# A change to a kernel

A Trainium2 kernel in raw Bass. Each change is traced through the code before it is run; then its result is given, and at the end why.

## The inputs

The reference program's inputs, by name, type and shape:

~~~text
x: float32 [3125, 256]
src: int32 [50000]
dst: int32 [50000]
edge_attr_16: float32 [50000, 16]
edge_type_3: int32 [50000]
node_type_6: int32 [3125]
L0_gnn_Wk: float32 [6, 256, 256]
L0_gnn_bk: float32 [6, 256]
L0_gnn_Wq: float32 [6, 256, 256]
L0_gnn_bq: float32 [6, 256]
L0_gnn_Wv: float32 [6, 256, 256]
L0_gnn_bv: float32 [6, 256]
L0_gnn_relation_pri: float32 [3, 8]
L0_gnn_Wa: float32 [3, 32, 32]
L0_gnn_Wm: float32 [3, 32, 32]
L0_gnn_ln_g: float32 [256]
L0_gnn_ln_b: float32 [256]
L0_mix_Wqkv: float32 [768, 256]
L0_mix_ln1_g: float32 [256]
L0_mix_ln1_b: float32 [256]
L0_mix_W1: float32 [256, 256]
L0_mix_b1: float32 [256]
L0_mix_W2: float32 [256, 256]
L0_mix_b2: float32 [256]
L0_mix_ln2_g: float32 [256]
L0_mix_ln2_b: float32 [256]
L0_ffn_attention_mask: float32 [8, 1, 1, 128]
L0_ffn_wr: float32 [256, 1]
L0_ffn_br: float32 [1]
L0_ffn_w1: float32 [256, 1024]
L0_ffn_b1: float32 [1024]
L0_ffn_w2: float32 [1024, 256]
L0_ffn_b2: float32 [256]
~~~

## The kernel

This version passes the check below. Parts that the changes do not touch are left out, as marked.

~~~python
from contextlib import ExitStack
import numpy as np
import concourse.bass as bass
import concourse.mybir as mybir
F32 = mybir.dt.float32
I32 = mybir.dt.int32
BF16 = mybir.dt.bfloat16
ALU = mybir.AluOpType
ACT = mybir.ActivationFunctionType
AX = mybir.AxisListType.X
RMAX = bass.bass_isa.ReduceOp.max
ds = bass.ds
P = 128
N, D = 3125, 256
C = D // P
H, DK = 8, 32
NTY, ETY = 6, 3
TH = ETY * H
NT = -(-N // P)
NP = NT * P
LAST = N - (NT - 1) * P
NS = (N + NTY * (P - 1)) // P
E = 50000
EG = 4
BT = 2 * EG
NB = -(-E // (P * BT))
ET = NB * BT
NG = ET // EG
NHG = 2 * NG
RING = 6
QRING = 4
WN = 21
KW = WN * ETY
NPASS = -(-N // (2 * WN))
ERAW = -(-ET // P)
UN, CG = 6, 3
NU = -(-NG // UN)
NCK = -(-NG // CG)
RW = 2 * WN
CR = CG * RW
HW = NHG // 2
# ... lines 42 to 48 stand in the diff
EPS_LN, EPS_ATTN = 1e-5, 1e-6
# ... lines 50 to 56 stand in the diff
    def scratch(name, shape, dt=F32):
        return nc.dram_tensor(name, shape, dt, kind="Internal").ap()
    kv_d = scratch("kv_scratch", (NP + NS * P, 2 * D))
    q_d = scratch("q_scratch", (NP + NS * P, ETY * D))
    xn_d = scratch("xn_scratch", (NP, D))
    mix_d = scratch("mix_scratch", (NP, D))
    agg_d = scratch("agg_scratch", (AR, D))
    v_d = scratch("edge_v_scratch", (NB, P, BT * D))
    x_d = a["x"]
    q_rows = q_d.rearrange("n (t d) -> (n t) d", d=D)
    with ExitStack() as ctx:
        def sb(name, shape, dt=F32):
            return ctx.enter_context(nc.sbuf_tensor(name, shape, dt))
        class Arena:
            def __init__(self, name, size):
                self.t, self.size, self.at = sb(name, [P, size]), size, 0
            def reset(self, at=0):
                self.at = at
            def take(self, *shape):
                n = int(np.prod(shape))
                v = self.t[:, self.at:self.at + n]
                self.at += n
                assert self.at <= self.size, self.at
                if len(shape) == 2:
                    return v.rearrange("p (a b) -> p a b", b=shape[1])
                if len(shape) == 3:
                    return v.rearrange("p (a b c) -> p a b c", b=shape[1], c=shape[2])
                if len(shape) == 4:
                    return v.rearrange("p (a b c d) -> p a b c d", b=shape[1], c=shape[2], d=shape[3])
                return v
        ident = sb("ident", [P, P])
        identb = sb("identb", [P, P], BF16)
        ones = sb("ones", [P, P])
        wqT = sb("wqT", [P, C, D])
        w1T = sb("w1T", [P, C, D])
        w2T = sb("w2T", [P, C, D])
        vec_names = ["L0_gnn_ln_g", "L0_gnn_ln_b", "L0_mix_ln2_g", "L0_mix_ln2_b", "L0_mix_b2", "L0_ffn_b2",
                     "L0_mix_ln1_g", "L0_mix_ln1_b"]
        vecs = {n: sb("v_" + n, [P, D]) for n in vec_names}
        wr = sb("wr", [P, D])
# ... lines 97 to 116 left out
        w_all = sb("w_all", [P, NT])
# ... lines 118 to 120 left out
        big = Arena("big", NG * C * 2 * KW + RING * EG * 2 * D)
        edge = Arena("edge", 7808)
        rows_1 = big.take(NT, D + 1)
        rows = rows_1[:, :, 0:D]
# ... lines 125 to 272 left out
        ga, xn = big.take(GR, D), big.take(GR, D)
        gb = big.take(3, D)
        x3 = big.take(XR, D)
        xo2 = big.take(D)
        fh = big.take(2, FJ, GT * P)
        sm3, mv3, rs3 = big.take(3, 6), big.take(3, 2), big.take(3, 2)
        sm4, mv4, rs4 = big.take(3, 6), big.take(3, 2), big.take(3, 2)
# ... lines 280 to 340 left out
        def at_least(eng, event, count):
            if count > 0:
                eng.wait_ge(event, count)
# ... lines 344 to 351 left out
        def type_marks(c, dve, in_t, tmp):
            for t in range(ETY):
                c(dve.scalar_tensor_tensor(tmp, typf[:, :], float(t), in_t, ALU.is_equal, ALU.mult))
                c(dve.tensor_scalar(mask3[:, :, t], tmp, 1.0, -BIG, ALU.subtract, ALU.mult))
# ... lines 356 to 371 left out
        xn_done, T_ps, cols_done, k_ps, min_done, exp_done, kf_done, acc_done = (
            sem(n) for n in ("xn", "xT_ps", "cols", "k_ps", "kmin", "kexp", "kf", "acc"))
# ... lines 374 to 388 left out
        with nc.Block() as block:
            @block.sync
            def _(sp):
# ... lines 392 to 397 left out
                for j in range(5):
                    n = 5 if j < 4 else 4
                    sp.dma_start(rows[:, 5 * j:5 * j + n, :],
# ... lines 401 to 403 left out
                sp.dma_start(rows[0:LAST, NT - 1, :], x_d[(NT - 1) * P:N, :]).then_inc(s_x, 16)
# ... lines 405 to 426 left out
                for name in mix_vecs:
                    sp.dma_start(vecs[name][:, :], a[name].rearrange("(r d) -> r d", r=1).to_broadcast([P, D])
# ... lines 429 to 441 left out
                for t in range(ETY):
                    sp.dma_start(q_d[N:NP, t * D:(t + 1) * D], rows[LAST:P, NT - 1, :]).then_inc(s_padst, 16)
# ... lines 444 to 449 left out
                def keep_mix(t):
# ... lines 451 to 453 left out
                    if t.t == 2:
                        for name in late_vecs:
                            sp.dma_start(vecs[name][:, :], a[name].rearrange("(r d) -> r d", r=1).to_broadcast([P, D])
                                         ).then_inc(s_late, 16)
                        sp.dma_start(wr[:, :], a["L0_ffn_wr"].rearrange("(r d) o -> r (d o)", r=1).to_broadcast([P, D])
# ... lines 459 to 469 left out
            def _(pool):
# ... lines 471 to 474 left out
                pool.memset(rows[:, NT - 1, :], 0.0).then_inc(s_clear, 1)
# ... lines 476 to 558 left out
                def gained(t):
                    if t is None:
                        return
                    if t.t == 0:
                        pool.wait_ge(s_pri, 1)
                    seen(pool, m_xh, t)
                    seen(pool, m_c, t.at(-3))
                    pool.tensor_tensor(x1g[:, t.t % 3, :], xh[:, t.k, :], vecs["L0_mix_ln1_g"][:, :], ALU.mult).then_inc(m_xg, 1)
# ... lines 567 to 570 left out
                for s in range(NS + 1):
                    t, m = Tile(s // 2, s % 2, NS), Tile(s // 2, s % 2, NT)
                    roots(m.at(-5), m_c, m_r2, 1)
                    gained(m.at(-2))
# ... lines 575 to 582 left out
            def _(act):
                def normalise(t):
# ... lines 585 to 588 left out
                    act.activation(rows[:, t, :], rows[:, t, :], ACT.Identity, bias=nmr_all[:, t:t + 1],
                                   scale=rstd_all[:, t:t + 1]).then_inc(xn_done, 1)
                def store_rows(t):
                    if t >= 0 and t % 5 == 4:
                        act.wait_ge(xn_done, t + 1)
                        act.dma_start(xn_d[(t - 4) * P:(t + 1) * P, :].rearrange("(t p) d -> p t d", p=P),
                                      rows[:, t - 4:t + 1, :]).then_inc(s_xnst, 16)
# ... lines 596 to 601 left out
                for t in range(NT):
                    front(t + 1)
                    act.wait_ge(k_ps, t + 1)
                    at_least(act, exp_done, t - 1)
                    act.activation(kmin[:, t % 2, :], ps[2 + t % 2][:, 0:D], ACT.Relu, scale=-1.0).then_inc(min_done, 1)
                    at_least(act, kf_done, t - 1)
# ... lines 608 to 694 left out
            def _(pe):
# ... lines 696 to 702 left out
                def front(t):
# ... lines 704 to 706 left out
                    at_least(pe, cols_done, t - 1)
                    for ch in range(C):
                        ins = pe.transpose(ps[t % 2][:, ch * P:(ch + 1) * P], rows[:, t, ch * P:(ch + 1) * P], ident[:, :])
# ... lines 710 to 719 left out
                def turn_edges(j, turn):
                    pe.wait_ge(s_rawf, 1)
                    at_least(pe, s_edge, turn)
# ... lines 723 to 728 left out
                for t in range(NT):
# ... lines 730 to 732 left out
                    at_least(pe, kf_done, t - 1)
# ... lines 734 to 878 left out
            def _(dve):
# ... lines 880 to 890 left out
                v3 = "p (y t) -> p y t"
                dve.tensor_copy(before_ty, ps[7][:, 0:NTY * NT].rearrange(v3, y=NTY))
                dve.tensor_copy(total_ty, ps[7][:, 256:256 + NTY * NT].rearrange(v3, y=NTY))
                c(dve.tensor_copy(scan[0], ps[7][:, 256:256 + NTY * NT].rearrange(v3, y=NTY)))
                def statistics(part):
                    first, end = PARTS[part], PARTS[part + 1]
                    for t in range(first, end):
# ... lines 898 to 901 left out
                        ins = dve.bn_stats(stats[:, t, :], rows[:, t, :])
                    c(ins)
                    for t in range(first, end):
                        ins = dve.bn_aggr(mv_all[:, t, :], stats[:, t, :])
                    ins.then_inc(s_var, 1)
                def front(part):
                    dve.wait_ge(s_rstd, part + 1)
                    for t in range(PARTS[part], PARTS[part + 1]):
                        dve.tensor_scalar(rows[:, t, :], rows[:, t, :], mv_all[:, t, 0:1], rstd_all[:, t:t + 1],
                                          ALU.subtract, ALU.mult).then_inc(xn_done, 1)
                statistics(0)
                step, at = 1, 0
                while step < NT:
                    dve.tensor_copy(scan[1 - at][:, :, 0:step], scan[at][:, :, 0:step])
                    c(dve.tensor_tensor(scan[1 - at][:, :, step:NT], scan[at][:, :, step:NT], scan[at][:, :, 0:NT - step],
                                        ALU.add))
                    step, at = 2 * step, 1 - at
# ... lines 919 to 926 left out
                def positions():
                    c(dve.tensor_tensor(before_ty, before_ty, scan[at], ALU.add))
                    c(dve.tensor_tensor(before_ty, before_ty, total_ty, ALU.subtract))
# ... lines 930 to 960 left out
                def distances():
                    c(dve.tensor_tensor(halves(rel), halves(dstf[:, :]),
                                        base0.rearrange("p (g k) -> p g k", k=1).to_broadcast([P, NHG, 2]), ALU.subtract))
                    c(dve.memset(next0, -BIG))
                    c(dve.tensor_tensor(next0[:, 0:NHG - 1], base0[:, 1:NHG], base0[:, 0:NHG - 1], ALU.subtract))
# ... lines 966 to 969 left out
                def outside():
                    c(dve.tensor_tensor(rel, valid[:, :], inw, ALU.subtract))
# ... lines 972 to 985 left out
                def scaled_blocks():
                    dve.wait_ge(s_bias, 16 * N_BIAS)
                    dve.wait_ge(s_bd, 16 * (P // DK) * 2)
                    c(dve.tensor_tensor(vecs["L0_mix_ln2_b"][:, :], vecs["L0_mix_ln2_b"][:, :], vecs["L0_gnn_ln_b"][:, :],
                                        ALU.add))
                    c(dve.tensor_tensor(vecs["L0_mix_b2"][:, :], vecs["L0_mix_b2"][:, :], vecs["L0_mix_ln1_b"][:, :], ALU.add))
# ... lines 992 to 1001 left out
                for t in range(NT):
                    at_least(dve, acc_done, t - 1)
# ... lines 1004 to 1089 left out
                def attend(t):
# ... lines 1091 to 1102 left out
                    cm(dve.tensor_tensor(tx[:, t.k, :], tx[:, t.k, :], rows[:, t.t, :], ALU.add))
                    cm(dve.bn_stats(sts[:, t.k, :], tx[:, t.k, :]))
                    dve.bn_aggr(mvs[:, t.k, :], sts[:, t.k, :]).then_inc(m_tx, 1)
                def residual(t):
# ... lines 1107 to 1112 left out
                    cm(dve.tensor_tensor(x2m[:, t.k, :], x2m[:, t.k, :], vecs["L0_mix_b2"][:, :], ALU.add))
                    cm(dve.bn_stats(sts[:, 2 + t.k, :], x2m[:, t.k, :]))
                    dve.bn_aggr(mvs[:, 2 + t.k, :], sts[:, 2 + t.k, :]).then_inc(m_c, 1)
                def finish(t):
# ... lines 1117 to 1119 left out
                    cm(dve.scalar_tensor_tensor(x2m[:, t.k, :], x2m[:, t.k, :], mvs[:, 2 + t.k, 0:1], vecs["L0_mix_ln2_g"][:, :],
                                                ALU.subtract, ALU.mult))
                    seen(dve, m_xin, t, 16)
                    cm(dve.tensor_tensor(xr[:, t.k, :], xr[:, t.k, :], vecs["L0_mix_ln2_b"][:, :], ALU.add))
# ... lines 1124 to 1168 left out
            def _(sp):
                def q_window(g):
                    s, u = g % QRING, g // QRING
                    at_least(sp, qd, g - QRING + 1)
# ... lines 1173 to 1192 left out
            def _(pool):
                def rows_of(g):
                    s = g % RING
                    at_least(pool, yd, g - RING + 1)
# ... lines 1197 to 1238 left out
            def _(act):
                def distances(g):
# ... lines 1241 to 1244 left out
                    at_least(act, qd, g - 1)
                    act.wait_ge(ab, g + 1)
                    act.activation(ohT[:, g % 2, :], dist, ACT.Relu, bias=ones[:, 0:1], scale=-1.0).then_inc(oh, 1)
                def onehots(g):
# ... lines 1249 to 1253 left out
                    at_least(act, oc, g)
# ... lines 1255 to 1259 left out
                    at_least(act, yd, g - RING + 1)
# ... lines 1261 to 1263 left out
                def exponentials(b):
# ... lines 1265 to 1267 left out
                    at_least(act, zz, b - 1)
                    at_least(act, ws, b - 1)
# ... lines 1270 to 1309 left out
            def _(pe):
                def spread_keys(g):
                    if not in_range(g):
                        return
                    at_least(pe, oh, g)
# ... lines 1315 to 1320 left out
                def target_rows(g):
# ... lines 1322 to 1326 left out
                    at_least(pe, pr, g - 1)
# ... lines 1328 to 1333 left out
                def window_sums(g):
# ... lines 1335 to 1338 left out
                    at_least(pe, ue, g)
# ... lines 1340 to 1360 left out
                def turn_maxima(b):
# ... lines 1362 to 1364 left out
                    at_least(pe, mr, b)
                    pe.transpose(ps[1][:, 0:P], mx[:, b % 2, :], ident[:, :]).then_inc(mT, 1)
                def spread_maxima(b):
# ... lines 1368 to 1370 left out
                    at_least(pe, sbt, b)
# ... lines 1372 to 1409 left out
            def _(dve):
# ... lines 1411 to 1429 left out
                def mark(b):
# ... lines 1431 to 1433 left out
                    at_least(dve, exd, b - 1)
# ... lines 1435 to 1438 left out
                def maxima(b):
# ... lines 1440 to 1442 left out
                    at_least(dve, mT, b - 1)
# ... lines 1444 to 1450 left out
                def subtract(b):
# ... lines 1452 to 1455 left out
                    dve.tensor_tensor(v, v, mB_ps.rearrange("p (k j) -> p k j", k=1).to_broadcast([P, BT, TH]), ALU.subtract
# ... lines 1457 to 1481 left out
                for b in range(NB + 2):
# ... lines 1483 to 1487 left out
                    subtract(b - 1)
# ... lines 1489 to 1496 left out
                with dve.If(n > 1):
# ... lines 1498 to 1522 left out
                    dve.tensor_tensor(fb_s3, fb_s3, mB_ps.rearrange("p (e j) -> p e j", e=1).to_broadcast([P, ET, TH]),
                                      ALU.subtract).then_inc(fb_f1, 1)
# ... lines 1525 to 1539 left out
                    with dve.Fori(0, NPASS) as r:
                        for hg in range(2):
                            cw.turn(2 * r + hg, 9)
                            cw(dve.tensor_scalar(fb_f, dstf[:, :], fb_off, None, ALU.subtract))
# ... lines 1544 to 1567 left out
                            settle(dve)
        new_stage()
        vc, pc = sem("vector_step"), sem("pool_step")
        s_mneg, s_fexp, s_fz, s_fac, s_fsp, s_fspc = (sem(n) for n in (
            "maxima_negated", "factors_exp", "totals_ps", "factors", "factors_ps", "factors_ready"))
        s_index, s_base, s_baseT, s_same, s_tail, s_nodes, s_zrow, s_zst = (sem(n) for n in (
            "index_constants", "bases_float", "bases_turned", "bases_compared", "tail_rows", "node_rows", "zero_row",
            "zero_row_stored"))
        sc_first, sc_second, ck_ps, ck_kept = (sem(n) for n in (
            "scaled_first", "scaled_second", "rows_ps", "rows_kept"))
        ck_st, mix_in = pair("rows_stored"), sem("mix_in")
        s_fw, s_head, s_tails = sem("ffn_weights_in"), pair("heads_in"), pair("tails_in")
        s_total, s_totalk, s_totalst = pair("totals_ps"), pair("totals_kept"), sem("totals_stored")
        ga_in, xn_in = ([sem(f"{n}{k}") for k in range(GR)] for n in ("agg_in", "xn_in"))
        ad, st3, v3, r3, g1, gs, st4, v4, r4, x3d, rwd, gt = (sem(n) for n in (
            "with_xn", "gnn_stats", "gnn_var", "gnn_rstd", "gained", "summed", "ffn_stats", "ffn_var", "ffn_rstd",
            "xf", "row", "gate"))
        x3_T, x3_Tc, h_ps, hd, y_in, y_ok, out_ok, out_st = (sem(n) for n in (
            "xf_turned", "xf_copied", "h_ps", "h", "y_ps", "y", "out", "out_stored"))
        s_const3, s_cnt, s_tot, s_eq, s_eqsum, vsel = (sem(n) for n in (
            "select_constants", "counted", "counts_summed", "equals_marked", "equals_summed", "select_step"))
        rows, cols = rows_c, cols_c
        def unit_groups(k):
            return min(UN, NG - k * UN)
        def chunk_groups(ck):
            return min(CG, NG - ck * CG)
        def chunks_through(k):
            return min(NCK, (k + 1) * (UN // CG))
        def scale(eng, k, ch):
            n, g0 = unit_groups(k), k * UN
            return eng.tensor_tensor(stg[k % 2][:, ch, :, 0:n * RW].rearrange("p t (g m) -> p t g m", g=n),
                                     ustore[:, g0:g0 + n, ch, :].rearrange("p g (m t) -> p t g m", t=ETY),
                                     fsp[:, ch, :, g0:g0 + n].rearrange("p t (g m) -> p t g m", m=1)
                                     .to_broadcast([P, ETY, n, RW]), ALU.mult)
        def period(p):
            return range(GT * p, min(NT, GT * p + GT))
        def slot_of(p, s):
            return p * (NQ + GT) + s - (GT if p else 0)
# ... lines 1606 to 1617 stand in the diff
                sp.dma_start(rows[:, :, :], mix_d.rearrange("(t p) d -> p t d", p=P)).then_inc(mix_in, 16)
                def load_heads(part):
                    sp.dma_start(heads[0:HW, part, :],
                                 agg_d[1 + part * HW * WN:1 + (part + 1) * HW * WN, :].rearrange("(p s) d -> p s d", s=WN)[:, 0, :]
                                 ).then_inc(s_head[part], 16)
                sp.dma_start(fw1, a["L0_ffn_w1"].rearrange("(c p) f -> p c f", p=P)).then_inc(s_fw, 16)
                sp.dma_start(fw2, a["L0_ffn_w2"].rearrange("(j p) d -> p j d", p=P)).then_inc(s_fw, 16)
                sp.wait_ge(s_zrow, 1)
                sp.dma_start(agg_d[0:1, :], zrow[0:1, :]).then_inc(s_zst, 16)
                for k in range(NU):
                    sp.wait_ge(ck_kept, chunks_through(k))
                    ck0 = k * (UN // CG)
                    full = sum(1 for ck in range(ck0, chunks_through(k)) if chunk_groups(ck) == CG)
                    if full:
                        sp.dma_start(agg_d[1 + ck0 * CR:1 + (ck0 + full) * CR, :].rearrange("(c p) d -> p c d", p=CR),
                                     keep[0:CR, k % 2, 0:full, :]).then_inc(ck_st[k % 2], 16)
                    else:
                        n = chunk_groups(ck0) * RW
                        sp.dma_start(agg_d[1 + ck0 * CR:1 + ck0 * CR + n, :], keep[0:n, k % 2, 0, :]).then_inc(ck_st[k % 2], 16)
                    if k == HALF_AT + 2:
                        for i in range(2):
                            sp.wait_ge(ck_st[i], 16 * ((HALF_AT + 2 - i) // 2))
                        load_heads(0)
                for i in range(2):
                    sp.wait_ge(ck_st[i], 16 * ((NU + 1 - i) // 2))
                load_heads(1)
                def load_xn(t):
                    at_least(sp, ad, t - GR + 1)
                    sp.dma_start(xn[:, t % GR, :], xn_d[t * P:(t + 1) * P, :]).then_inc(xn_in[t % GR], 16)
                sp.wait_ge(sc_first, NU)
                sp.wait_ge(sc_second, NU)
                for t in range(GR):
                    load_xn(t)
                for m in range(2):
                    sp.wait_ge(s_totalk[m], 1)
                    sp.dma_start(agg_d[T_AT + m * HW:T_AT + (m + 1) * HW, :], total[0:HW, m, :]).then_inc(s_totalst, 16)
                sp.wait_ge(s_totalst, 32)
                for t in range(GR, NT):
                    load_xn(t)
                for t in range(NT):
                    n = P if t < NT - 1 else LAST
                    sp.wait_ge(out_ok, t + 1)
                    sp.dma_start(out[t * P:t * P + n, :], rows[0:n, t, :]).then_inc(out_st, 16)
                sp.wait_ge(out_st, 16 * NT)
            @block.gpsimd
            def _(pool):
# ... lines 1664 to 1666 left out
                pool.tensor_copy(tail_f, tail_i)
                pool.tensor_copy(node_f, node_i3).then_inc(s_index, 1)
                pool.wait_ge(s_tail, 1)
                pool.wait_ge(s_zst, 16)
                for i in range(2):
                    pool.wait_ge(ck_st[i], 16 * ((HALF_AT + 2 - i) // 2))
                def load_tails(part):
                    pool.indirect_dma_start(tails[0:HW, part, :], None, agg_d[0:1 + (T_AT - 1 if part else (HALF_AT + 1) * UN * RW), :],
                                            bass.IndirectOffsetOnAxis(ap=tail_i[0:HW, part:part + 1], axis=0)
                                            ).then_inc(s_tails[part], 16)
                load_tails(0)
                pool.wait_ge(sc_first, NU)
                pool.wait_ge(sc_second, NU)
                pool.iota(digits_i, pattern=[[1, 15]], base=1, channel_multiplier=0)
                pool.memset(flip_i, -1)
                pool.memset(top_i, -2 ** 31)
                c(pool.memset(limit, -BIG))
                c(pool.memset(tri3, 1.0))
                c(pool.affine_select(out=tri3, in_=tri3, compare_op=ALU.is_ge, fill=0.0, base=-1,
                                     pattern=[[1, P]], channel_multiplier=-1))
                pool.affine_select(out=limit, in_=limit, compare_op=ALU.is_ge, fill=BIG, base=LAST - 1,
                                   pattern=[[0, 1]], channel_multiplier=-1).then_inc(s_const3, 1)
                for i in range(2):
                    pool.wait_ge(ck_st[i], 16 * ((NU + 1 - i) // 2))
                load_tails(1)
                def gather(t):
                    if t >= NT:
                        return
                    at_least(pool, g1, t - GR + 1)
                    pool.indirect_dma_start(ga[:, t % GR, :], None, agg_d[0:AR, :],
                                            bass.IndirectOffsetOnAxis(ap=node_i3[:, t:t + 1], axis=0)
                                            ).then_inc(ga_in[t % GR], 16)
                def root(t, ready, mv, rs, done):
                    if not 0 <= t < NT:
                        return
                    pool.wait_ge(ready, t + 1)
                    pool.tensor_scalar(rs[:, t % 3, 1:2], mv[:, t % 3, 1:2], EPS_LN, None, ALU.add).then_inc(done, 1)
                    pool.wait_ge(done, 2 * t + 1)
# ... lines 1705 to 1716 stand in the diff
                act.activation(fexp[0:TH, :], mall[0:TH, :], ACT.Exp, bias=mneg[0:TH, :]).then_inc(s_fexp, 1)
                act.wait_ge(s_fsp, 1)
                for ch in range(C):
                    ins = act.activation(fsp[:, ch, :, :].rearrange("p t g -> p (t g)"), ps[1 + ch][:, 0:ETY * NG], ACT.Copy)
                ins.then_inc(s_fspc, 1)
                for ck in range(NCK):
                    k, n = ck // (UN // CG), chunk_groups(ck) * RW
                    act.wait_ge(ck_ps, ck + 1)
                    at_least(act, ck_st[k % 2], 16 * (k // 2))
                    act.activation(keep[0:n, k % 2, ck % (UN // CG), :], ps[4 + ck % 4][0:n, 0:D], ACT.Copy).then_inc(ck_kept, 1)
                act.wait_ge(s_total[0], 1)
                act.activation(total[0:HW, 0, :], ps[0][0:HW, 0:D], ACT.Copy).then_inc(s_totalk[0], 1)
                def put(t):
                    act.wait_ge(x3_T, t + 1)
                    act.activation(cols[:, :, t * P:(t + 1) * P], chunks(ps[6 + t % 2][:, 0:D]), ACT.Copy).then_inc(x3_Tc, 1)
                def puts(first, last):
                    for t in range(first, last):
                        put(t)
                    return max(first, last)
                def gelu(p, q):
                    w = len(period(p)) * P
                    at_least(act, y_in, min(NT, GT * (p - 1)))
                    act.wait_ge(h_ps, p * NQ + q + 1)
                    for j in range(FS):
                        f = q * FS + j
                        ins = act.activation(fh[:, p % 2, f, 0:w], hslot[q % 2][:, j * GT * P:j * GT * P + w],
                                             ACT.Gelu_apprx_tanh, bias=fb1[:, f:f + 1])
                    ins.then_inc(hd, 1)
                n = puts(0, GT)
                for p in range(NPER + 1):
                    if p < NPER:
                        for q in range(NQ):
                            gelu(p, q)
                            n = puts(n, turned(p, q))
                    if p > 0:
                        for t in period(p - 1):
                            n = puts(n, turned(p, NQ + t % GT))
            @block.tensor
            def _(pe):
# ... lines 1756 to 1768 left out
                for ck in range(NCK):
                    k, n, at = ck // (UN // CG), chunk_groups(ck) * RW, ck % (UN // CG) * CR
                    at_least(pe, ck_kept, ck - 3)
# ... lines 1772 to 1788 left out
                def turn(t):
                    pe.wait_ge(x3d, t + 1)
                    at_least(pe, x3_Tc, t - 1)
                    for ch in range(C):
                        ins = pe.transpose(ps[6 + t % 2][:, ch * P:(ch + 1) * P], x3[:, t % XR, ch * P:(ch + 1) * P], ident[:, :])
                    ins.then_inc(x3_T, 1)
# ... lines 1795 to 1798 left out
                def up(p, q):
                    w = len(period(p)) * P
                    pe.wait_ge(x3_Tc, min(NT, GT * (p + 1)))
                    at_least(pe, hd, p * NQ + q - 1)
                    for j in range(FS):
                        f = q * FS + j
                        for ch in range(C):
                            ins = pe.matmul(hslot[q % 2][:, j * GT * P:j * GT * P + w], fw1[:, ch, f * P:(f + 1) * P],
                                            cols[:, ch, GT * p * P:GT * p * P + w], start=(ch == 0), stop=(ch == C - 1))
                    ins.then_inc(h_ps, 1)
                def down(t):
                    p = t // GT
                    pe.wait_ge(hd, (p + 1) * NQ)
                    at_least(pe, y_ok, t - 1)
                    for f in range(FJ):
                        ins = pe.matmul(ps[4 + t % 2][:, 0:D], fh[:, p % 2, f, t % GT * P:(t % GT + 1) * P], fw2[:, f, :],
                                        start=(f == 0), stop=(f == FJ - 1))
                    ins.then_inc(y_in, 1)
                def count(slot):
                    r = slot - COUNT_AT
# ... lines 1819 to 1827 left out
                n = turns(0, GT)
                for p in range(NPER + 1):
                    if p < NPER:
                        for q in range(NQ):
                            up(p, q)
                            n = turns(n, turned(p, q))
                            count(slot_of(p, q))
                    if p > 0:
                        for t in period(p - 1):
                            down(t)
                            n = turns(n, turned(p, NQ + t % GT))
                            count(y_slot(t))
            @block.vector
            def _(dve):
# ... lines 1842 to 1856 left out
                def shared_nodes():
# ... lines 1858 to 1866 left out
                    c(dve.tensor_tensor(slot_p[0:HW, :], base_p[0:HW, 1, :], base_p[0:HW, 0, :], ALU.subtract))
# ... lines 1868 to 1872 left out
                    c(dve.tensor_tensor(step_f[:, 1:NHG], base_f[:, 1:NHG], base_f[:, 0:NHG - 1], ALU.subtract))
                    c(dve.tensor_scalar(step_f, step_f, 4096.0, None, ALU.add))
                def last_base(t):
                    c(dve.scalar_tensor_tensor(junk, base_f[:, 0:NHG], node_f[:, t:t + 1], step_f, ALU.is_le, ALU.mult,
                                               accum_out=last_f[:, t:t + 1]))
                def node_rows():
                    c(dve.tensor_copy(last_i, last_f))
                    c(dve.tensor_scalar(cnt_i, last_i, 12, None, ALU.arith_shift_right))
                    c(dve.tensor_scalar(last_i, last_i, 4095, None, ALU.bitwise_and))
                    c(dve.tensor_copy(cnt_f, cnt_i))
                    c(dve.tensor_copy(last_f, last_i))
                    c(dve.tensor_tensor(last_f, node_f, last_f, ALU.subtract))
                    c(dve.tensor_scalar(is_head, last_f, 0.0, None, ALU.is_equal))
                    c(dve.tensor_scalar(no_row, cnt_f, 0.0, None, ALU.is_equal))
                    c(dve.scalar_tensor_tensor(no_row, last_f, float(WN), no_row, ALU.is_ge, ALU.max))
                    c(dve.scalar_tensor_tensor(last_f, cnt_f, float(WN), last_f, ALU.mult, ALU.add))
                    c(dve.scalar_tensor_tensor(cnt_f, cnt_f, float(T_AT + WN - 2), last_f, ALU.add, ALU.subtract))
                    c(dve.tensor_tensor(cnt_f, cnt_f, is_head, ALU.mult))
                    c(dve.tensor_tensor(last_f, last_f, cnt_f, ALU.add))
                    c(dve.tensor_scalar(cnt_f, last_f, -1.0, float(WN - 1), ALU.mult, ALU.add))
                    c(dve.tensor_tensor(cnt_f, cnt_f, no_row, ALU.mult))
                    c(dve.tensor_tensor(last_f, last_f, cnt_f, ALU.add))
                    dve.tensor_scalar(node_i3, last_f, float(1 - WN), None, ALU.add).then_inc(s_nodes, 1)
                dve.wait_ge(s_fspc, 1)
                at = 0
                for k in range(NU):
                    at_least(dve, ck_ps, chunks_through(k - 2) if k > 1 else 0)
                    scale(dve, k, 0).then_inc(sc_first, 1)
                    scale(dve, k, 1).then_inc(sc_second, 1)
                    if k == 1:
                        shared_nodes()
                    elif k > 1:
                        for t in range(at, min(NT, at + 2)):
                            last_base(t)
                        at = min(NT, at + 2)
                assert at == NT
                node_rows()
                dve.wait_ge(s_total[1], 1)
                dve.tensor_copy(total[0:HW, 1, :], ps[1][0:HW, 0:D]).then_inc(s_totalk[1], 1)
                def keep_y(t):
# ... lines 1913 to 1970 stand in the diff
                cs(dve.tensor_scalar(w_all[:, :], w_all[:, :], br[:, :], None, ALU.add))
                cs(dve.tensor_tensor(w_all[:, NT - 1:NT], w_all[:, NT - 1:NT], limit, ALU.min))
                def digit(r):
                    shift = 32 - BITS * (r + 1)
                    if r == 0:
                        def as_float(v, key, n):
                            cs(dve.tensor_scalar(v, key, 31, None, ALU.arith_shift_right))
                            cs(dve.tensor_tensor(v, v, flip_i.to_broadcast([P, n]), ALU.bitwise_xor))
                            cs(dve.tensor_tensor(v, v, top_i.to_broadcast([P, n]), ALU.bitwise_or))
                            cs(dve.tensor_tensor(v, v, key, ALU.bitwise_xor))
                        cs(dve.tensor_scalar(cand_i, digits_i, shift, None, ALU.logical_shift_left))
                        as_float(bits_i, cand_i, 15)
                    else:
                        cs(dve.scalar_tensor_tensor(bits_i, digits_i, shift, theta_i.to_broadcast([P, 15]),
                                                    ALU.logical_shift_left, ALU.bitwise_xor))
                    cs(dve.tensor_tensor(reach, w_all[:, :].rearrange("p (a t) -> p a t", a=1).to_broadcast([P, 15, NT]),
                                         bits_i.bitcast(F32).rearrange("p (a t) -> p a t", t=1).to_broadcast([P, 15, NT]),
                                         ALU.is_ge))
                    dve.tensor_reduce(counts, reach, AX, ALU.add).then_inc(s_cnt, 1)
                    dve.wait_ge(s_tot, r + 1)
                    cs(dve.scalar_tensor_tensor(enough, ps[7][:, 0:15], float(KSEL), ones[:, 0:15], ALU.is_ge, ALU.mult,
                                                accum_out=room))
                    cs(dve.tensor_copy(digit_i, room))
                    if r == 0:
                        cs(dve.tensor_scalar(digit_i, digit_i, shift, None, ALU.logical_shift_left))
                        as_float(theta_i, digit_i, 1)
                    else:
                        cs(dve.scalar_tensor_tensor(theta_i, digit_i, shift, theta_i, ALU.logical_shift_left,
                                                    ALU.bitwise_xor))
                for r in range(ROUNDS):
                    while n < NT and y_slot(n) < COUNT_AT + r:
                        keep_y(n)
                        n += 1
                    digit(r)
                theta = theta_i.bitcast(F32)
                dve.tensor_scalar(marks[:, 1, :], w_all[:, :], theta, None, ALU.is_gt)
                dve.tensor_scalar(marks[:, 0, :], w_all[:, :], theta, None, ALU.is_equal).then_inc(s_eq, 1)
                while n < NT and y_slot(n) < COUNT_AT + ROUNDS:
                    keep_y(n)
                    n += 1
                dve.wait_ge(s_eqsum, 1)
                cs(dve.tensor_reduce(room, ps[7][:, NT:2 * NT], AX, ALU.add))
                cs(dve.tensor_scalar(room, room, -1.0, float(KSEL), ALU.mult, ALU.add))
                cs(dve.tensor_copy(run[0], ps[7][:, 0:NT]))
                cs(dve.tensor_tensor(ahead, ps[7][:, 64:64 + NT], run[0], ALU.subtract))
                step, at = 1, 0
                while step < NT:
                    dve.tensor_copy(run[1 - at][:, 0:step], run[at][:, 0:step])
                    cs(dve.tensor_tensor(run[1 - at][:, step:NT], run[at][:, step:NT], run[at][:, 0:NT - step], ALU.add))
                    step, at = 2 * step, 1 - at
                cs(dve.tensor_tensor(ahead, ahead, run[at], ALU.add))
                cs(dve.scalar_tensor_tensor(ahead, ahead, room, marks[:, 0, :], ALU.is_lt, ALU.mult))
                cs(dve.tensor_tensor(ahead, ahead, marks[:, 1, :], ALU.add))
                cs(dve.tensor_tensor(sel[:, :], ahead, w_all[:, :], ALU.mult))
                def output(t):
                    dve.wait_ge(y_ok, t + 1)
                    row = rows[:, t, :].rearrange("p (c n) -> p c n", c=C)
                    dve.scalar_tensor_tensor(row, cols[:, :, t * P:(t + 1) * P], sel[:, t:t + 1], row, ALU.mult, ALU.add
                                             ).then_inc(out_ok, 1)
# ... lines 2030 to 2041 stand in the diff
        "L0_ffn_w1", "L0_ffn_w2", "L0_ffn_b2"]
def kernel(**inputs):
    import concourse.bacc as _bacc
    from concourse.bass_utils import run_bass_kernel_spmd as _run
    nc = _bacc.Bacc("TRN2", target_bir_lowering=False, num_devices=1)
    lay = {name: np.ascontiguousarray(inputs[name]) for name in _INS}
    lay["mix_WqkvT"] = np.ascontiguousarray(np.asarray(inputs["L0_mix_Wqkv"]).T)
    lay["mix_W1T"] = np.ascontiguousarray(np.asarray(inputs["L0_mix_W1"]).T)
    lay["mix_W2T"] = np.ascontiguousarray(np.asarray(inputs["L0_mix_W2"]).T)
    lay["mix_b1_cols"] = np.ascontiguousarray(np.asarray(inputs["L0_mix_b1"]).reshape(-1, P).T)
    lay["ffn_b1_cols"] = np.ascontiguousarray(np.asarray(inputs["L0_ffn_b1"]).reshape(-1, P).T)
    for name in ("ln1_g", "ln1_b"):
        lay["mix_" + name + "_cols"] = np.ascontiguousarray(np.asarray(inputs["L0_mix_" + name]).reshape(-1, P).T)
    lay["gnn_bq_cols"] = np.ascontiguousarray(np.asarray(inputs["L0_gnn_bq"]).reshape(NTY, C, P).transpose(2, 0, 1))
    lay["gnn_WaT"] = np.ascontiguousarray(np.asarray(inputs["L0_gnn_Wa"]).transpose(0, 2, 1))
    arrays, args = {}, {}
    for name, v in lay.items():
        arrays[f"in_{name}"] = v
        args[name] = nc.dram_tensor(f"in_{name}", v.shape, mybir.dt.from_np(v.dtype), kind="ExternalInput").ap()
    out = nc.dram_tensor("out_0", (N, D), F32, kind="ExternalOutput").ap()
    build(nc, args, out)
    r = _run(nc, [arrays], core_ids=[0])
    return r.results[0]["out_0"]
~~~

## The check

Each version is built for the chip and then run in the instruction-level simulator with its race detector on. The run must end, and the outputs must be finite and agree with the reference within bounds. A version can fail by a data race, a semaphore race, a deadlock, NaN or inf, wrong values, a read of memory that it has not written, or a refusal by the build. The simulator fills memory that was never written with NaN and refuses most reads of bytes that still belong to an earlier tile.

## Change 1, to the kernel above

~~~diff
--- before.py
+++ after.py
@@ -42,7 +42,7 @@
 HALF_AT = 8
 T_AT = 1 + NG * RW
 AR = T_AT + NHG
-GR, XR, LEAD = 8, 6, 6
+GR, XR = 8, 6
 F = 4 * D
 FJ = F // P
 KSEL = max(1, int(0.5 * N)) - 1
@@ -50,7 +50,8 @@
 BIG = -3.0e38
 EMPTY = -1.0e30
 BITS, ROUNDS = 4, 8
-GT, NQ, COUNT_AT = 2, 2, 34
+GT, NQ, COUNT_AT = 2, 2, 28
+TURNS = 7, 8
 FS = FJ // NQ
 NPER = -(-NT // GT)
 def build(nc, a, out):
@@ -1606,12 +1607,12 @@
         def y_slot(t):
             return slot_of(t // GT + 1, NQ + t % GT)
         def turned(p, s):
-            n = GT + 3 * (slot_of(p, s) + 1) // 4
+            n = GT + TURNS[0] * (slot_of(p, s) + 1) // TURNS[1]
             if s >= (NQ + GT - 2 if p else NQ - 1):
                 n = max(n, GT * (p + 2))
             return min(NT, n)
-        def y_step(t):
-            return GT + 2 - (-3 * (y_slot(t) + 1) // 4)
+        def normed_before(t):
+            return min(NT, GT + 1 - (-TURNS[0] * (y_slot(t) + 1) // TURNS[1]))
         with nc.Block() as block:
             @block.sync
             def _(sp):
@@ -1705,12 +1706,17 @@
                     pool.tensor_tensor(rs[:, t % 3, 0:1], rs[:, t % 3, 1:2], nhalf[:, 0:1], ALU.pow).then_inc(done, 1)
                 pool.wait_ge(s_nodes, 1)
                 pool.wait_ge(s_totalst, 32)
-                for t in range(LEAD):
+                for t in range(3):
                     gather(t)
-                for t in range(NT + 1):
+                for t in range(0, NT, 2):
                     root(t, v3, mv3, rs3, r3)
-                    root(t - 1, v4, mv4, rs4, r4)
-                    gather(t + LEAD)
+                    if t == 0:
+                        gather(3)
+                    root(t + 1, v3, mv3, rs3, r3)
+                    root(t, v4, mv4, rs4, r4)
+                    root(t + 1, v4, mv4, rs4, r4)
+                    gather(t + 4)
+                    gather(t + 5)
             @block.scalar
             def _(act):
                 act.wait_ge(s_mneg, 1)
@@ -1913,58 +1919,83 @@
                     dve.wait_ge(y_in, t + 1)
                     dve.tensor_tensor(cols[:, :, t * P:(t + 1) * P], chunks(ps[4 + t % 2][:, 0:D]),
                                       chunks(vecs["L0_ffn_b2"][:, :]), ALU.add).then_inc(y_ok, 1)
-                def layer_norms(i):
-                    new, mid, old = i < NT, 0 <= i - 1 < NT, i >= 2
-                    m, o = i - 1, i - 2
-                    if new:
-                        k = i % GR
-                        dve.wait_ge(ga_in[k], 16 * (i // GR + 1))
-                        dve.wait_ge(xn_in[k], 16 * (i // GR + 1))
-                        dve.tensor_tensor(ga[:, k, :], ga[:, k, :], xn[:, k, :], ALU.add).then_inc(ad, 1)
-                    if mid:
-                        dve.wait_ge(r3, 2 * m + 2)
-                        at_least(dve, rwd, m - 2)
-                        dve.scalar_tensor_tensor(gb[:, m % 3, :], ga[:, m % GR, :], mv3[:, m % 3, 0:1], vecs["L0_gnn_ln_g"][:, :],
-                                                 ALU.subtract, ALU.mult).then_inc(g1, 1)
-                    if new:
-                        dve.wait_ge(ad, i + 1)
-                        dve.bn_stats(sm3[:, i % 3, :], ga[:, k, :]).then_inc(st3, 1)
-                    if old:
-                        dve.wait_ge(r4, 2 * o + 2)
-                        at_least(dve, x3_T, o - XR + 1)
-                        at_least(dve, gt, o - XR + 1)
-                        dve.tensor_scalar(x3[:, o % XR, :], gb[:, o % 3, :], mv4[:, o % 3, 0:1], rs4[:, o % 3, 0:1], ALU.subtract,
-                                          ALU.mult).then_inc(x3d, 1)
-                    if mid:
-                        dve.wait_ge(g1, m + 1)
-                        dve.scalar_tensor_tensor(gb[:, m % 3, :], gb[:, m % 3, :], rs3[:, m % 3, 0:1], rows[:, m, :], ALU.mult,
-                                                 ALU.add).then_inc(gs, 1)
-                    if old:
-                        dve.wait_ge(x3d, o + 1)
-                        dve.wait_ge(gs, o + 1)
-                        dve.tensor_tensor(rows[:, o, :], gb[:, o % 3, :], x3[:, o % XR, :], ALU.add).then_inc(rwd, 1)
-                    if new:
-                        dve.wait_ge(st3, i + 1)
-                        at_least(dve, r3, 2 * (i - 2))
-                        dve.bn_aggr(mv3[:, i % 3, :], sm3[:, i % 3, :]).then_inc(v3, 1)
-                    if mid:
-                        dve.wait_ge(gs, m + 1)
-                        dve.bn_stats(sm4[:, m % 3, :], gb[:, m % 3, :]).then_inc(st4, 1)
-                    if old:
-                        at_least(dve, gt, o)
-                        dve.tensor_tensor_reduce(xo2, x3[:, o % XR, :], wr[:, :], 1.0, 0.0, ALU.mult, ALU.add,
-                                                 w_all[:, o:o + 1]).then_inc(gt, 1)
-                    if mid:
-                        dve.wait_ge(st4, m + 1)
-                        at_least(dve, r4, 2 * (m - 2))
-                        dve.bn_aggr(mv4[:, m % 3, :], sm4[:, m % 3, :]).then_inc(v4, 1)
+                def with_mix_input(i):
+                    k = i % GR
+                    dve.wait_ge(ga_in[k], 16 * (i // GR + 1))
+                    dve.wait_ge(xn_in[k], 16 * (i // GR + 1))
+                    dve.tensor_tensor(ga[:, k, :], ga[:, k, :], xn[:, k, :], ALU.add).then_inc(ad, 1)
+                def gnn_stats(i):
+                    dve.wait_ge(ad, i + 1)
+                    dve.bn_stats(sm3[:, i % 3, :], ga[:, i % GR, :]).then_inc(st3, 1)
+                def gnn_var(i):
+                    dve.wait_ge(st3, i + 1)
+                    at_least(dve, r3, 2 * (i - 2))
+                    dve.bn_aggr(mv3[:, i % 3, :], sm3[:, i % 3, :]).then_inc(v3, 1)
+                def gained(i):
+                    at_least(dve, rwd, i - 2)
+                    dve.scalar_tensor_tensor(gb[:, i % 3, :], ga[:, i % GR, :], mv3[:, i % 3, 0:1], vecs["L0_gnn_ln_g"][:, :],
+                                             ALU.subtract, ALU.mult).then_inc(g1, 1)
+                def with_rows(i):
+                    dve.wait_ge(r3, 2 * i + 2)
+                    dve.wait_ge(g1, i + 1)
+                    dve.scalar_tensor_tensor(gb[:, i % 3, :], gb[:, i % 3, :], rs3[:, i % 3, 0:1], rows[:, i, :], ALU.mult,
+                                             ALU.add).then_inc(gs, 1)
+                def ffn_stats(i):
+                    dve.wait_ge(gs, i + 1)
+                    dve.bn_stats(sm4[:, i % 3, :], gb[:, i % 3, :]).then_inc(st4, 1)
+                def ffn_var(i):
+                    dve.wait_ge(st4, i + 1)
+                    at_least(dve, r4, 2 * (i - 2))
+                    dve.bn_aggr(mv4[:, i % 3, :], sm4[:, i % 3, :]).then_inc(v4, 1)
+                def normed(i):
+                    dve.wait_ge(r4, 2 * i + 2)
+                    at_least(dve, x3_T, i - XR + 1)
+                    at_least(dve, gt, i - XR + 1)
+                    dve.tensor_scalar(x3[:, i % XR, :], gb[:, i % 3, :], mv4[:, i % 3, 0:1], rs4[:, i % 3, 0:1], ALU.subtract,
+                                      ALU.mult).then_inc(x3d, 1)
+                def row_so_far(i):
+                    dve.wait_ge(x3d, i + 1)
+                    dve.tensor_tensor(rows[:, i, :], gb[:, i % 3, :], x3[:, i % XR, :], ALU.add).then_inc(rwd, 1)
+                def gate(i):
+                    at_least(dve, gt, i)
+                    dve.tensor_tensor_reduce(xo2, x3[:, i % XR, :], wr[:, :], 1.0, 0.0, ALU.mult, ALU.add,
+                                             w_all[:, i:i + 1]).then_inc(gt, 1)
+                def normalise_pair(a):
+                    b = a + 1 if a + 1 < NT else None
+                    for step in (with_mix_input, gnn_stats, gnn_var):
+                        step(a)
+                    if b:
+                        for step in (with_mix_input, gnn_stats, gnn_var):
+                            step(b)
+                    gained(a)
+                    if a > 0:
+                        row_so_far(a - 2)
+                        gate(a - 2)
+                    if b:
+                        gained(b)
+                    with_rows(a)
+                    ffn_stats(a)
+                    if b:
+                        with_rows(b)
+                    ffn_var(a)
+                    if b:
+                        ffn_stats(b)
+                        ffn_var(b)
+                    if a > 0:
+                        row_so_far(a - 1)
+                        gate(a - 1)
+                    normed(a)
+                    if b:
+                        normed(b)
                 dve.wait_ge(mix_in, 16)
                 n = 0
-                for i in range(NT + 2):
-                    layer_norms(i)
-                    while n < NT and y_step(n) <= i:
+                for i in range(0, NT, 2):
+                    normalise_pair(i)
+                    while n < NT and normed_before(n) <= i + 2:
                         keep_y(n)
                         n += 1
+                row_so_far(NT - 1)
+                gate(NT - 1)
                 cs = Chain(dve, vsel)
                 dve.wait_ge(s_const3, 1)
                 dve.wait_ge(gt, NT)
@@ -2030,12 +2061,12 @@
                 dve.wait_ge(rwd, NT)
                 m = 0
                 while m < NT:
+                    for t in range(m, min(m + 5, n)):
+                        output(t)
+                    m = min(m + 5, n)
                     if n < NT:
                         keep_y(n)
                         n += 1
-                    for t in range(m, min(m + 3, n)):
-                        output(t)
-                    m = min(m + 3, n)
 _INS = ["x", "src", "dst", "edge_type_3", "node_type_6", "L0_gnn_Wk", "L0_gnn_Wq", "L0_gnn_bk",
         "L0_gnn_bv", "L0_gnn_Wv", "L0_gnn_relation_pri", "L0_gnn_Wm", "L0_gnn_ln_g", "L0_gnn_ln_b",
         "L0_mix_b2", "L0_mix_ln1_g", "L0_mix_ln1_b", "L0_mix_ln2_g", "L0_mix_ln2_b", "L0_ffn_wr", "L0_ffn_br",
~~~

### Trace

1. The diff by hunk.
- Hunk 1: `LEAD` goes; `GR`=8 and `XR`=6 stay.
- Hunk 2: `COUNT_AT` 34 to 28; new `TURNS` = 7, 8.
- Hunk 3: `turned` uses 7/8 in place of 3/4; `y_step` becomes `normed_before`, capped at `NT`.
- Hunk 4: Pool gathers and roots go in pairs (`ga`, `rs3`, `rs4`; `ga_in`, `r3`, `r4`).
- Hunk 5: `layer_norms` is split into small functions that `normalise_pair` calls (`ga`, `gb`, `x3`, `mv3`, `mv4`, `sm3`, `sm4`, `rows`, `w_all`); `keep_y` placement follows `normed_before`.
- Hunk 6: the tail runs up to 5 `output` calls before each `keep_y`.

2. Constants. NT = ceil(3125/128) = 25, which is odd. The pair loop takes a = 0, 2, ..., 24, and the last pair has b = None. `if b:` is safe because b is at least 1. `LEAD` has no printed use left.

3. Pool order. Gathers 0..2 are issued first. At t=0: v3 root 0, gather 3, v3 root 1, v4 roots 0 and 1, gathers 4 and 5. Pair a+2 on DVE needs gathers a+2 and a+3, issued no later than the iteration t=a-2 or the prologue. `gather(t)` needs `g1` at t-7; gather 8, at t=4, needs g1 ≥ 1, given by `gained(0)` in pair 0. Root 25 returns by `if not 0 <= t < NT`. Does DVE wait on a root that Pool has put behind something DVE has not reached? `with_rows(a)` needs v3 root a, and v3 root a+1 follows only `gnn_var(a+1)`, already issued by DVE. The v4 root a needs `ffn_var(a)`, issued before `normed(a)`. No cycle there.

4. Slots of three. `gained(i)` overwrites `gb` slot i%3, last read by `row_so_far(i-3)`. `at_least(dve, rwd, i - 2)` is that count. For b = a+1 it needs rwd ≥ a-1, met by `row_so_far(a-2)` just ahead. For a it needs a-2, met by `row_so_far(a-3)` at the end of the preceding pair. `gnn_var(i)` keeps `at_least(dve, r3, 2 * (i - 2))`, which is root i-3 finished. `x3` slots: `normed(i)` needs x3_T and gt at i-5, and `gate(i-6)` is always earlier. These close.

5. Read of `mv3` by `gained`. The removed code had `dve.wait_ge(r3, 2*m + 2)` before this instruction, which put the completed `bn_aggr` (through v3 and Pool) before the read. Now `gained(i)` waits only on `rwd`, and `wait_ge(r3, ...)` sits in `with_rows`. Which line now orders `gnn_var(i)`, writing `mv3[:, i % 3, :]`, with `gained(i)`, reading `mv3[:, i % 3, 0:1]`? Both are on DVE. The Trainium skill's Vector engine page says that the pipeline drain does not make a same-engine read-after-write safe, and names a statistic used as the next op's per-partition scalar as stale every time; it wants a semaphore (one intervening op also removed the effect on silicon).

6. Pair 0, by hand. `gnn_var(0)` is followed by `gnn_stats(1)`, and `gnn_var(1)` waits st3 ≥ 2. Vector is a strict FIFO and its ops do not overtake each other, so that wait covers `gnn_var(0)`; `gained(0)` is safe. Next: `gnn_var(1)` writes `mv3[:, 1]`; `gained(0)` has at_least(rwd, -2), no wait; a > 0 is false; `gained(1)` has at_least(rwd, -1), no wait. So `gained(1)` reads `mv3[:, 1, 0:1]` with only one DVE op and no semaphore since the write.

7. Middle pair, a=4. `gained(5)` waits rwd ≥ 3, given by `row_so_far(2)`, which was issued after `gnn_var(5)`. Its completion covers the statistic. `gained(4)` is covered by st3 ≥ 6. The middle pairs are ordered, so the hole lies at the ends.

8. Last pair, a=24. b is None, so the queue is `gnn_var(24)` then `gained(24)`. The latter waits rwd ≥ 22, that is `row_so_far(21)`, completed in pair 22's first half or earlier work; specifically `row_so_far(21)` is the a-1 call of pair 22, still long before `gnn_var(24)`. `mv3[:, 0, 0:1]` is therefore read by the very next DVE instruction as its scalar pointer, with nothing ordering it. This is exactly the skill page's stale case. It does not depend on timing of other engines.

9. Other same-engine reads. `gnn_stats` waits ad; `with_rows` waits g1 and r3; `ffn_stats` waits gs; `ffn_var` waits st4; `normed` waits r4; `row_so_far` waits x3d; `gate` reads `x3` after that same wait, and `xo2` is guarded by gt. All these keep their line; only `gained` lost it.

10. `turned` and the banks. Turns use `ps[6 + t % 2]`, and the counts use `ps[7]`. After slot 26, `turned` gives 2 + 7·27//8 = 25, so all turns are issued before slot 28's count. Lines 1819 to 1827 are left out; the printed order shows no clash of turns with counts.

11. `keep_y` placement. `normed_before(n)` is min(25, 3 + ceil(7(y_slot+1)/8)). At i=24 the test is `normed_before(n) <= 26`, which the cap at 25 makes true for every n. So DVE issues `keep_y` through 24 there, before `digit(0)`. `keep_y(13)` waits y_in ≥ 14; y_slot(13) = 29. PE reaches count(28) first, round 0. `counts` and `s_cnt` come only from `digit(0)`, behind `keep_y(24)`. If the unprinted count body waits `s_cnt`, as the handshake `s_cnt`/`s_tot` requires of it, PE stops at slot 28 and DVE at `keep_y(13)`: a hang. The old `y_step` had no cap: ≤ 26 stopped at y_slot 28, below 34.

12. Tail. `output` runs for t < n, then one `keep_y`; n is not 0 there, and m stalls only until n grows. It closes.

13. Weighing. Two faults stand. The hang of step 11 comes after pair 24's instructions and leans on an unprinted line. The unordered read of `mv3` comes at pair 0 in `gained(1)`, and again at pair 24 in `gained(24)` with no instruction between, both ahead of the point where the hang would set in. A race detector that follows semaphores meets the read first. The forecast is a data race on `mv3`, with a hang as the second possibility.

Verdict before the run: it fails with a data race (chance of passing: 3 in 100).

### Result

The version failed with a data race.

~~~text
RaceCondition: Single-core race (core 0)
READ(big) without proper synchronization with prior op WRITE(big) which is DVE instruction #1269, but this READ is only synchronized with DVE instructions through #1268.
Prior Instruction I-19304 : DVE BNStatsAggregate wait:S[s2_gnn_stats]>=2 out=[dt.float32@big_set+17172:[[36984, 128], [1, 2]]] in=[dt.float32@big_set+17158:[[36984, 128], [1, 6]]]  update:S[s2_gnn_var]++1
Current Instruction I-19306 : DVE TensorScalarPtr out=[dt.float32@big_set+10752:[[36984, 128], [1, 256]]] in=[dt.float32@big_set+6656:[[36984, 128], [1, 256]], dt.float32@big_set+17172:[[36984, 128], [1, 1]], dt.float32@v_L0_gnn_ln_g_set:[[256, 128], [1, 256]]] op0=AluOpType.subtract reverse0=False op1=AluOpType.mult reverse1=False apply_transpose=False is_tensor_scalar_addr=False is_scalar_tensor_tensor=True is_tensor_tensor_scan=False negate_second_output=False  update:S[s2_gained]++1
~~~

## Trying a fix

Step 6 found it: I-19304, DVE #1269, is `gnn_var(1)`; I-19306, synchronised only through #1268, is `gained(1)`, both at +17172. A wait on `v3` in `gained` also covers step 8's `gained(24)`. Step 11's likely hang is mended too: the drain stops at `COUNT_AT`.

~~~diff
--- before.py
+++ after.py
@@ -1934,4 +1934,5 @@
                 def gained(i):
                     at_least(dve, rwd, i - 2)
+                    dve.wait_ge(v3, i + 1)
                     dve.scalar_tensor_tensor(gb[:, i % 3, :], ga[:, i % GR, :], mv3[:, i % 3, 0:1], vecs["L0_gnn_ln_g"][:, :],
                                              ALU.subtract, ALU.mult).then_inc(g1, 1)
@@ -1992,5 +1993,5 @@
                 for i in range(0, NT, 2):
                     normalise_pair(i)
-                    while n < NT and normed_before(n) <= i + 2:
+                    while n < NT and y_slot(n) < COUNT_AT and normed_before(n) <= i + 2:
                         keep_y(n)
                         n += 1
~~~

`gnn_var(i)` raises `v3` to i + 1 on completion and stands earlier in the DVE queue, so the new wait orders the read and cannot block on Pool. With the bound, `keep_y(11)`, slot 25, is the last before `digit(0)`, and the digit loop resumes at `keep_y(12)`. What remains is the left-out count body: the last use of `ps[7]` by a turn now lies closer to slot 28. A pass is likely. Chance of passing: 86 in 100.

The patched version passed the check.

The run confirms that the patched version passes; it was not run on a chip. The wait cures the race. In middle pairs it repeats order that other waits give, so it binds only in `gained(1)` and `gained(24)`. The second hunk was not tested alone, and its hang rests on a guess at the left-out `count` body. It moves the `keep_y` calls from tile 12 on behind `digit(0)`; the pairs and the rest of the change stand.

## Why change 1 failed

Order on one engine does not make a read-after-write safe: the skill page on the Vector engine says so. Before the change `dve.wait_ge(r3, 2 * m + 2)` stood ahead of this read and ordered it through Pool's root, which waits for `v3`. By that page one op in between removed the stale read, so `gained(1)` may come out right on a chip; `gained(24)` directly follows `gnn_var(24)` and is likely harmed (not run).

The trace in hindsight. The forecast was right, by the true cause. Steps 5 and 6 decided it.

Step 3's bound on the gathers of pair a+2 is false for a = 0: pair 2 needs gather 3, which is issued in iteration t = 0, behind v3 root 0; no cycle follows, since `gnn_var(0)` comes earlier on DVE. Step 8 is false in "completed in pair 22's first half": `row_so_far(21)` is that pair's `a - 1` call, after `ffn_var(b)`. Step 9 is false in "only `gained` lost it": `row_so_far` also lost `dve.wait_ge(gs, o + 1)`, harmlessly, since `ffn_stats(i)` waits for `gs` earlier on DVE.

Step 11's hang rests on the left-out `count` body, and no run showed it. The patched version does not have that order: with `y_slot(n) < COUNT_AT` the pair loop's `keep_y` stops after tile 11, slot 25, before count slot 28.

To carry over. When one function is split into reordered steps on the Vector engine, check for each step that a wait still covers the producer of every operand it reads, per-partition scalars included, above all in the first and last trips, where guards on earlier trips emit no wait or are already met.
